# A change to a kernel

A Trainium2 kernel in raw Bass. Each change is traced through the code before it is run; then its result is given, and at the end why.

## The inputs

From the reference program:

~~~python
kernel_name = 'mk_metaformer_d1_conv_nhwc128_r4_08b6ea'
~~~

The reference program's inputs, by name, type and shape:

~~~text
x: float32 [1, 128, 128, 32]
L0_conv_Z_mask_row: float32 [1, 128, 128]
L0_conv_ln1_w: float32 [32]
L0_conv_ln1_b: float32 [32]
L0_conv_lrp_w: float32 [64, 32]
L0_conv_lrp_b: float32 [64]
L0_conv_gate_w: float32 [64, 32]
L0_conv_gate_b: float32 [64]
L0_conv_og_w: float32 [32, 32]
L0_conv_og_b: float32 [32]
L0_conv_ln2_w: float32 [32]
L0_conv_ln2_b: float32 [32]
L0_conv_op_w: float32 [32, 32]
L0_conv_out_bias: float32 [32]
L0_ffn_router_w: float32 [32, 8]
L0_ffn_router_b: float32 [8]
L0_ffn_expert_w: float32 [8, 32, 32]
L0_ffn_expert_b: float32 [8, 32]
~~~

## The kernel

This version passes the check below. Parts that the changes do not touch are left out, as marked.

~~~python
from contextlib import ExitStack
import concourse.bass as bass
from concourse import mybir
P = 128
N = 128
C = 32
E = 8
R = P // C
F1 = 4 * C
G = 8
JG = N // G
W = JG * C
CH = JG // R
PARTS = 3
KW = R * PARTS * E
LN_C_EPS = 1e-6
LN_EPS = 1e-5
ALU = mybir.AluOpType
ACT = mybir.ActivationFunctionType
F32 = mybir.dt.float32
BF16 = mybir.dt.bfloat16
AX_X = mybir.AxisListType.X
EARLY = [("w1", R * F1), ("b1", R * F1), ("ln1_w", 1), ("ln1_b", 1), ("centre", P), ("mean", P), ("ident", P),
         ("mask", N)]
LATE = [("w4", R * 2 * C), ("router", R * E), ("expert", 2 * C), ("expert_b", 2 * C), ("ln2_w", 1), ("ln2_b", 1),
        ("og_b", R * C), ("out_b", C), ("router_b", E), ("part", PARTS), ("sel", 2 * R * P), ("prio", E)]
def columns(parts):
    at, out = 0, {}
    for name, width in parts:
        out[name] = (at, width)
        at += width
    return out, at
def bass_metaformer(nc, x_k, x_i, early, late, out):
    ecol, EW = columns(EARLY)
    lcol, LW = columns(LATE)
    with ExitStack() as ctx:
        def sb(name, width, dt=F32):
            return ctx.enter_context(nc.sbuf_tensor(name, [P, width], dt))
        def sem(name):
            return ctx.enter_context(nc.semaphore(name))
        def grid(ap, inner=C):
            return ap.rearrange("p (j c) -> p j c", c=inner)
        ps = ctx.enter_context(nc.psum_tensor("ps", [P, 8, 512], F32))
        xk = sb("xk", N * C)
        xi = sb("xi", N * C)
# ... lines 46 to 48 left out
        x1 = xk
        x1F = lr[:, 0:N * C]
        x1c = lr[:, N * C:2 * N * C]
        early_sb = sb("early_sb", EW)
        late_sb = sb("late_sb", LW)
        ering = sb("ering", 2 * W)
        fring = sb("fring", 2 * W)
# ... lines 56 to 58 left out
        nmean, ssum, std, rstd = (stats[:, n * N:(n + 1) * N] for n in range(4))
# ... lines 60 to 70 left out
        w4in = sb("w4in", R * 2 * C)
        cb = sb("cb", C)
        rcm = sb("rcm", R * (C + E))
        selb = sb("selb", 2 * R * P, BF16)
        logit = sb("logit", N * E)
        tk = [sb(f"tk{n}", N * E) for n in range(3)]
        pair = sb("pair", 4 * N)
        w3 = sb("w3", N * PARTS * E, BF16)
        w3F = sb("w3F", N * N // R, BF16)
        xrep = sb("xrep", R * W)
        def ecp(name):
            a, w = ecol[name]
            return early_sb[:, a:a + w]
        def lcp(name):
            a, w = lcol[name]
            return late_sb[:, a:a + w]
        ident = ecp("ident")
        mask = ecp("mask")
        centre = ecp("centre")
# ... lines 90 to 99 left out
        s_var = sem("variance_ready")
        s_std = sem("std_ready")
# ... lines 102 to 135 left out
            ("candidates_marked", "candidates_ranked", "logit_difference_ready", "probabilities_ready",
             "remainder_ready", "part_ready"))
        s_rstd1 = sem("mixer_rstd_ready")
        s_var5 = sem("x1_variance_ready")
        s_std5 = sem("x1_std_ready")
        s_wt = sem("weights_transposed")
        s_wf = sem("w3F_ready")
        s_xh = sem("xhat_ready")
        s_rep = sem("xhat_replicated")
        s_xr = sem("xrep_ready")
        s_wb = sem("weights_spread")
        s_pr = sem("products_ready")
        s_y = sem("experts_summed")
        s_yf = sem("result_F_ready")
        s_bk = sem("result_transposed")
        s_o = sem("result_T_ready")
        s_out = [sem(f"out_stored{n}") for n in range(2)]
        s_rstd = sem("rstd_ready")
        block = ctx.enter_context(nc.Block())
        SPREAD = [2, 3, 6, 7]
        def prod(slot, n):
            return (tri, triF)[slot][:, n * W:(n + 1) * W]
        def xhat4(slot):
            return xi[:, slot * R * W:(slot + 1) * R * W]
        def w3part(n, part):
            return w3[:, :].rearrange("p (h j n e) -> p h j n e", h=2, n=PARTS, e=E)[:, n, :, part, :]
        yF = sq
        ident_b = sb("ident_b", P, BF16)
        def wait(eng, semaphore, value):
            if not isinstance(value, int) or value > 0:
                eng.wait_ge(semaphore, value)
        def groups(eng, body):
            body(0, 0)
            body(1, 1)
            with eng.Fori(1, G // 2) as turn:
                body(turn * 2, 0)
                body(turn * 2 + 1, 1)
        def ahead(eng, first, then):
            first(0, 0)
            first(1, 1)
            then(0, 0)
            first(2, 0)
            then(1, 1)
            with eng.Fori(1, G // 2 - 1) as turn:
                first(turn * 2 + 1, 1)
                then(turn * 2, 0)
                first(turn * 2 + 2, 0)
                then(turn * 2 + 1, 1)
            first(G - 1, 1)
            then(G - 2, 0)
            then(G - 1, 1)
        def far_ahead(eng, first, then):
            for g in range(2):
                first(g + 2, g)
                then(g, g)
            with eng.Fori(1, G // 2 - 1) as turn:
                for n in range(2):
                    first(turn * 2 + (n + 2), n)
                    then(turn * 2 + n, n)
            then(G - 2, 0)
            then(G - 1, 1)
        def between(eng, before, first, after):
            first(0, 0)
            before(0, 0)
            first(1, 1)
            after(0, 0)
            before(1, 1)
            first(2, 0)
            after(1, 1)
            with eng.Fori(1, G // 2 - 1) as turn:
                for n in range(2):
                    before(turn * 2 + n, n)
                    first(turn * 2 + (n + 1), 1 - n)
                    after(turn * 2 + n, n)
            before(G - 2, 0)
            first(G - 1, 1)
            after(G - 2, 0)
            before(G - 1, 1)
            after(G - 1, 1)
        QJ = N // 4
        HN = N // 2
        X1_LAG = 2
        def centre_quarter(eng, n):
            v = grid(xk[:, n * QJ * C:(n + 1) * QJ * C])
            m = nmean[:, n * QJ:(n + 1) * QJ].unsqueeze(2).broadcast_to([P, QJ, C])
            return eng.tensor_tensor(v, v, m, ALU.add)
        def half(slot, p):
            b = 4 * slot + 2 * p
            return ps[:, b:b + 2, :].rearrange("p b (r f) -> p (b r) f", f=F1)
        @block.sync
        def _(sp):
            QW = N * C // 4
            for n in range(4):
                sp.dma_start(xk[:, n * QW:(n + 1) * QW], x_k[:, n * QW:(n + 1) * QW]).then_inc(s_xk[n], 16)
                if n == 1:
                    sp.dma_start(early_sb[:, :], early).then_inc(s_early, 16)
            sp.dma_start(late_sb[:, :], late).then_inc(s_late, 16)
            sp.dma_start(xi[:, :], x_i).then_inc(s_xi, 16)
            def store(g, slot):
                sp.wait_ge(s_o, g + 1)
                sp.dma_start(out[:, bass.ds(g * W, W)], ering[:, slot * W:(slot + 1) * W])\
                    .then_inc(s_out[slot], 16)
            groups(sp, store)
            for stored in s_out:
                sp.wait_ge(stored, 16 * G // 2)
        @block.gpsimd
        def _(pool):
            pool.memset(ones_b[:, :], 1.0).then_inc(s_ones, 1)
            pool.memset(ones_f[:, :], 1.0).then_inc(s_ones, 1)
            for n in (1, 2):
                pool.wait_ge(s_mean, n)
                centre_quarter(pool, n).then_inc(s_cent[n], 1)
            def masked(g, slot):
                for p in range(2):
                    pool.wait_ge(s_gate, 2 * g + (p + 1))
                    v = grid(gates[:, (2 * slot + p) * W:(2 * slot + p + 1) * W], 2 * C)
                    m = mask[:, bass.ds(g * JG + 8 * p, 8)].unsqueeze(2).broadcast_to([P, 8, 2 * C])
                    pool.tensor_tensor(v, v, m, ALU.mult).then_inc(s_gm, 1)
            groups(pool, masked)
            pool.wait_ge(s_xi, 16)
            pool.wait_ge(s_trs, 4)
            pool.wait_ge(s_trd, 4)
            def residual(g, slot):
                pool.tensor_tensor(xi[:, bass.ds(g * W, W)], xi[:, bass.ds(g * W, W)],
                                   tri[:, bass.ds(g * W, W)], ALU.add).then_inc(s_res, 1)
            groups(pool, residual)
            def shifted(g, slot):
                pool.wait_ge(s_u1, g + 1)
                v = grid(sq[:, slot * W:(slot + 1) * W])
                pool.tensor_tensor(v, v, cb[:, :].unsqueeze(1).broadcast_to([P, JG, C]), ALU.add)\
                    .then_inc(s_u2, 1)
            groups(pool, shifted)
            for n in range(2):
                for at in (0, 2):
                    v = grid(tk[at][:, n * HN * E:(n + 1) * HN * E], E)
                    pool.wait_ge(s_cand[n], at // 2 + 1)
                    pool.tensor_tensor(v, v, lcp("prio").unsqueeze(1).broadcast_to([P, HN, E]),
                                       ALU.mult).then_inc(s_rank[n], 1)
            pool.wait_ge(s_rstd, 2)
            def xhat(g, slot):
                wait(pool, s_rep, 4 * g - 4)
                pool.tensor_tensor(xhat4(slot).rearrange("p (j e c) -> p j e c", e=R, c=C),
                                   grid(x1c)[:, bass.ds(g * JG, JG), :].unsqueeze(2).broadcast_to([P, JG, R, C]),
                                   rstd[:, bass.ds(g * JG, JG)].unsqueeze(2).unsqueeze(3).broadcast_to([P, JG, R, C]),
                                   ALU.mult).then_inc(s_xh, 1)
            groups(pool, xhat)
        @block.scalar
        def _(act):
            def square_quarter(n):
                act.wait_ge(s_cent[n], 1)
                wait(act, s_sum, n - 1)
                act.activation(gates[:, (n % 2) * QJ * C:(n % 2 + 1) * QJ * C], xk[:, n * QJ * C:(n + 1) * QJ * C],
                               ACT.Square).then_inc(s_sq, 1)
            def root(n, ready, done, count):
                act.wait_ge(ready, count)
                act.activation(std[:, n * HN:(n + 1) * HN], ssum[:, n * HN:(n + 1) * HN], ACT.Sqrt).then_inc(done, 1)
            for n in range(2):
                square_quarter(2 * n)
                square_quarter(2 * n + 1)
                root(n, s_var, s_std, n + 1)
            def evacuate(g, slot):
                act.wait_ge(s_tp, g + 1)
                act.activation(fring[:, slot * W:(slot + 1) * W], ps[:, 4 * slot, :], ACT.Copy, bias=1.0).then_inc(s_xT, 1)
            def gate(p):
                def body(g, slot):
                    act.wait_ge(s_proj, 2 * g + (p + 1))
                    act.activation(grid(gates[:, (2 * slot + p) * W:(2 * slot + p + 1) * W], 2 * C),
                                   half(slot, p)[:, :, 0:2 * C], ACT.Sigmoid).then_inc(s_gate, 1)
                return body
            between(act, gate(0), evacuate, gate(1))
            for b in range(0, 8, 2):
                act.wait_ge(s_tri, b + 1)
                act.activation(grid(tri[:, :])[:, :, 4 * b:4 * b + 4].rearrange("p j c -> p c j"),
                               ps[:, b, :].rearrange("p (c j) -> p c j", c=4), ACT.Copy).then_inc(s_trs, 1)
            def triF_copy(g, slot):
                act.wait_ge(s_t4, g + 1)
                act.activation(triF[:, bass.ds(g * W, W)], ps[:, slot, :], ACT.Copy).then_inc(s_f4, 1)
            def square4(g, slot):
                act.wait_ge(s_c4, g + 1)
                wait(act, s_v4, g - 1)
                act.activation(gates[:, slot * W:(slot + 1) * W], ps[:, 2 + slot, :], ACT.Square).then_inc(s_q4, 1)
            ahead(act, triF_copy, square4)
            for n in range(2):
                root(n, s_var, s_std, 3 + n)
            def out_gate(g, slot):
                act.wait_ge(s_go, g + 1)
                wait(act, s_u3, g - 1)
                act.activation(grid(gates[:, slot * W:(slot + 1) * W]),
                               grid(ps[:, 4 + 2 * slot, :]),
                               ACT.Sigmoid).then_inc(s_gs, 1)
            def x1F_copy(g, slot):
                act.wait_ge(s_t5, g + 1)
                act.activation(x1F[:, g * W:(g + 1) * W], ps[:, slot, :], ACT.Copy).then_inc(s_f5, 1)
            rc = ps[:, 2:4, 0:2 * R * (C + E)].rearrange("p b (j f) -> p b j f", f=C + E)
            def square5(g, slot):
                act.wait_ge(s_c5, g + 1)
                act.activation(x1c[:, g * W:(g + 1) * W].rearrange("p (b j c) -> p b j c", b=2, c=C),
                               rc[:, :, :, 0:C], ACT.Copy).then_inc(s_l5, 1)
                act.activation(logit[:, g * JG * E:(g + 1) * JG * E].rearrange("p (b j c) -> p b j c", b=2, c=E),
                               rc[:, :, :, C:C + E], ACT.Copy).then_inc(s_l5, 1)
                wait(act, s_v5, g - 1)
                act.activation(gates[:, (2 + slot) * W:(3 + slot) * W].rearrange("p (b j c) -> p b j c", b=2, c=C),
                               rc[:, :, :, 0:C], ACT.Square).then_inc(s_q5, 1)
# ... lines 339 to 348 left out
            def probabilities(n):
                lo, hi = n * HN, (n + 1) * HN
                act.wait_ge(s_diff[n], 1)
                act.activation(pair[:, 2 * N + lo:2 * N + hi], pair[:, N + lo:N + hi], ACT.Sigmoid,
                               scale=-1.0).then_inc(s_prob[n], 1)
                act.activation(pair[:, 3 * N + lo:3 * N + hi], pair[:, N + lo:N + hi], ACT.Sigmoid)\
                   .then_inc(s_prob[n], 1)
            def round_part(n, part):
                act.wait_ge(s_rem[n], part + 1)
                act.activation(w3part(n, part), grid(tk[0][:, n * HN * E:(n + 1) * HN * E], E),
                               ACT.Copy).then_inc(s_part[n], 1)
            def w3F_copy(g):
                act.wait_ge(s_wt, g + 1)
                act.activation(w3F[0:KW, g * W:(g + 1) * W], ps[0:KW, g % 2, 0:W // 2].bitcast(BF16),
                               ACT.Copy).then_inc(s_wf, 1)
            probabilities(0)
            round_part(0, 0)
            round_part(0, 1)
            probabilities(1)
            round_part(0, 2)
            for g in range(G // 2):
                w3F_copy(g)
            for part in range(PARTS):
                round_part(1, part)
            for g in range(G // 2, G):
                w3F_copy(g)
            def replicate(g, slot):
                for r in range(R):
                    act.wait_ge(s_rep, 4 * g + (r + 1))
                    wait(act, s_pr, 8 * g + (2 * r - 6))
                    act.activation(xrep[:, r * W:(r + 1) * W], ps[:, r % 2, :], ACT.Copy, bias=1.0).then_inc(s_xr, 1)
            def result(g, slot, stored):
                act.wait_ge(s_bk, g + 1)
                wait(act, s_out[slot], 16 * stored)
                act.activation(ering[:, slot * W:(slot + 1) * W], ps[:, 4 + slot, :], ACT.Copy).then_inc(s_o, 1)
            replicate(0, 0)
            replicate(1, 1)
            replicate(2, 0)
            result(0, 0, 0)
            replicate(3, 1)
            result(1, 1, 0)
            with act.Fori(2, G // 2) as turn:
                for n in range(2):
                    replicate(turn * 2 + n, n)
                    result(turn * 2 + (n - 2), n, turn - 1)
            result(G - 2, 0, G // 2 - 1)
            result(G - 1, 1, G // 2 - 1)
        @block.tensor
        def _(pe):
            pe.wait_ge(s_lnb, 1)
            pe.matmul(ps[:, 7, :], lnb[:, :], ecp("w1"), start=True, stop=False)
            pe.matmul(ps[:, 7, :], centre, w1in[:, :], start=False, stop=True).then_inc(s_brow, 1)
            pe.wait_ge(s_w1, 1)
            def turn_x(g, slot):
                pe.wait_ge(s_xs, g + 1)
                wait(pe, s_lr, 2 * g - 3)
                for q in range(CH):
                    t = pe.transpose(ps[:, 4 * slot, q * P:(q + 1) * P],
                                     ering[:, slot * W + q * P:slot * W + (q + 1) * P], ident)
                t.then_inc(s_tp, 1)
            def project(p):
                def body(g, slot):
                    if p == 0:
                        pe.wait_ge(s_xT, g + 1)
                    else:
                        wait(pe, s_lr, 2 * g - 2)
                    for q in range(2 * p, 2 * p + 2):
                        m = pe.matmul(ps[:, 4 * slot + q, :], fring[:, slot * W + q * P:slot * W + (q + 1) * P],
                                      w1[:, :], start=True, stop=True)
                    m.then_inc(s_proj, 1)
                return body
            between(pe, project(0), turn_x, project(1))
            pe.wait_ge(s_lr, 2 * G)
            for c in range(C):
                m = pe.matmul(ps[:, c // 4, (c % 4) * N:(c % 4 + 1) * N], lr[:, c * N:(c + 1) * N],
                              lr[:, (C + c) * N:(C + c + 1) * N], start=True, stop=True)
                if c % 4 == 3:
                    m.then_inc(s_tri, 1)
            def turn_tri(g):
                for q in range(CH):
                    t = pe.transpose(ps[:, g % 2, q * P:(q + 1) * P], tri[:, g * W + q * P:g * W + (q + 1) * P], ident)
                t.then_inc(s_t4, 1)
            def centre_tri(g):
                pe.wait_ge(s_f4, g + 1)
                if g >= 2:
                    pe.wait_ge(s_q4, g - 1)
                for q in range(CH):
                    m = pe.matmul(ps[:, 2 + g % 2, q * P:(q + 1) * P], triF[:, g * W + q * P:g * W + (q + 1) * P],
                                  centre, start=True, stop=True)
                m.then_inc(s_c4, 1)
            pe.wait_ge(s_trs, 4)
# ... lines 440 to 447 left out
            pe.wait_ge(s_lnb, 2)
            pe.matmul(ps[:, 4, 0:R * 2 * C], lnb[:, :], lcp("w4"), start=True, stop=True).then_inc(s_brow, 1)
            pe.matmul(ps[:, 5, 0:R * 2 * C], centre, w4in[:, :], start=True, stop=True).then_inc(s_brow, 1)
            pe.matmul(ps[:, 6, 0:R * E], centre, lcp("router"), start=True, stop=True).then_inc(s_brow, 1)
            pe.matmul(ps[:, 7, 0:2 * C], centre, lcp("expert"), start=True, stop=True).then_inc(s_brow, 1)
            pe.wait_ge(s_w4, 1)
            def gate_update(g):
                if g >= 2:
                    pe.wait_ge(s_gs, g - 1)
                    pe.wait_ge(s_u1, g - 1)
                for q in range(CH):
                    chunk = triF[:, g * W + q * P:g * W + (q + 1) * P]
                    cols = slice(q * P, (q + 1) * P)
                    pe.matmul(ps[:, 4 + 2 * (g % 2), cols], chunk, w4[:, 0:P], start=True, stop=False)
                    pe.matmul(ps[:, 4 + 2 * (g % 2), cols], ones_b[:, :], bias4[:, :], start=False, stop=True)
                    m = pe.matmul(ps[:, 5 + 2 * (g % 2), cols], chunk, w4[:, P:2 * P], start=True, stop=True)
                m.then_inc(s_go, 1)
            def turn_x1(g):
                pe.wait_ge(s_x1, g + 1)
                for q in range(CH):
                    t = pe.transpose(ps[:, g % 2, q * P:(q + 1) * P], x1[:, g * W + q * P:g * W + (q + 1) * P], ident)
                t.then_inc(s_t5, 1)
            def centre_x1(g):
                pe.wait_ge(s_f5, g + 1)
                wait(pe, s_q5, g)
                if g == 0:
                    pe.wait_ge(s_q4, G)
                for q in range(CH):
                    m = pe.matmul(ps[:, 2 + q // 2, (q % 2) * R * (C + E):(q % 2 + 1) * R * (C + E)],
                                  x1F[:, g * W + q * P:g * W + (q + 1) * P], rcm[:, :], start=True, stop=True)
                m.then_inc(s_c5, 1)
            for t in range(G + X1_LAG + 1):
                if t < G:
                    gate_update(t)
                if X1_LAG <= t < G + X1_LAG:
                    g = t - X1_LAG
                    wait(pe, s_f5, g - 1)
                    turn_x1(g)
                if t > X1_LAG:
                    centre_x1(t - X1_LAG - 1)
            for g in range(G):
                if g % (G // 2) == 0:
                    pe.wait_ge(s_part[g // (G // 2)], PARTS)
                if g >= 2:
                    pe.wait_ge(s_wf, g - 1)
                for q in range(CH):
                    n = g * CH + q
                    t = pe.transpose(ps[0:KW, g % 2, q * P // 2:(q + 1) * P // 2].bitcast(BF16),
                                     w3[:, n * KW:(n + 1) * KW], ident_b[:, :])
                t.then_inc(s_wt, 1)
            pe.wait_ge(s_wf, G)
            pe.wait_ge(s_q5, G)
            def spread(g, slot, r):
                if r == 0:
                    pe.wait_ge(s_xh, g + 1)
                wait(pe, s_xr, 4 * g + (r - 1))
                for q in range(CH):
                    at = (q * R + r) * P
                    t = pe.transpose(ps[:, r % 2, q * P:(q + 1) * P], xhat4(slot)[:, at:at + P], ident)
                t.then_inc(s_rep, 1)
                for h in range(2):
                    n = 2 * r + h
                    wait(pe, s_pr, 8 * g + (n - 3))
                    pe.matmul(ps[:, SPREAD[n % 4], :], selb[0:KW, (r * 2 + h) * P:(r * 2 + h + 1) * P],
                              w3F[0:KW, bass.ds(g * W, W)], start=True, stop=True).then_inc(s_wb, 1)
            def sum_experts(g, slot, h):
                if h == 0:
                    wait(pe, s_o, g - 1)
                    pe.wait_ge(s_pr, 8 * g + 8)
                for r in range(R):
                    m = pe.matmul(ps[C * r:C * r + C, 4 + slot, :], wexp[:, h * C:(h + 1) * C],
                                  prod(slot, 2 * r + h), start=(h == 0), stop=(h == 1))
                if h == 1:
                    m.then_inc(s_y, 1)
            def turn_back(g, slot):
                pe.wait_ge(s_yf, g + 1)
                for q in range(CH):
                    t = pe.transpose(ps[:, 4 + slot, q * P:(q + 1) * P],
                                     yF[:, slot * W + q * P:slot * W + (q + 1) * P], ident)
                t.then_inc(s_bk, 1)
            def step(g, slot, sums, backs):
                spread(g, slot, 0)
                spread(g, slot, 1)
                if sums:
                    sum_experts(g - 1, 1 - slot, 0)
                spread(g, slot, 2)
                if sums:
                    sum_experts(g - 1, 1 - slot, 1)
                spread(g, slot, 3)
                if backs:
                    turn_back(g - 2, slot)
            step(0, 0, False, False)
            step(1, 1, True, False)
            step(2, 0, True, True)
            step(3, 1, True, True)
            with pe.Fori(2, G // 2) as turn:
                for n in range(2):
                    step(turn * 2 + n, n, True, True)
            turn_back(G - 2, 0)
            sum_experts(G - 1, 1, 0)
            sum_experts(G - 1, 1, 1)
            turn_back(G - 1, 1)
        @block.vector
        def _(dve):
            steps = [0]
            def link(ins):
                steps[0] += 1
                ins.then_inc(s_dve, 1)
                dve.wait_ge(s_dve, steps[0])
            def over(small, n, inner):
                return small.unsqueeze(2).broadcast_to([P, n, inner])
            def split_selected(value, other, part, to):
                sel = lcp("part")
                link(dve.tensor_copy(part, value))
                link(dve.tensor_scalar(other, part, sel[:, 0:1], None, ALU.mult))
                link(dve.tensor_tensor(value, value, part, ALU.subtract))
                link(dve.tensor_copy(part, value))
                link(dve.scalar_tensor_tensor(out=other, in0=part, scalar=sel[:, 1:2], in1=other,
                                              op0=ALU.mult, op1=ALU.add))
                link(dve.tensor_tensor(value, value, part, ALU.subtract))
                link(dve.tensor_copy(part, value))
                link(dve.scalar_tensor_tensor(out=to, in0=part, scalar=sel[:, 2:3], in1=other,
                                              op0=ALU.mult, op1=ALU.add))
            def sum_quarter(n):
                dve.wait_ge(s_xk[n], 16)
                link(dve.tensor_reduce(ssum[:, n * QJ:(n + 1) * QJ], grid(xk[:, n * QJ * C:(n + 1) * QJ * C]),
                                       AX_X, ALU.add))
                m = dve.tensor_scalar(nmean[:, n * QJ:(n + 1) * QJ], ssum[:, n * QJ:(n + 1) * QJ], -1.0 / C, None,
                                      ALU.mult)
                if n in (1, 2):
                    m.then_inc(s_mean, 1)
                else:
                    link(m)
                    centre_quarter(dve, n).then_inc(s_cent[n], 1)
            def sum_squares(n):
                dve.wait_ge(s_sq, n + 1)
                dve.tensor_reduce(ssum[:, n * QJ:(n + 1) * QJ], grid(gates[:, (n % 2) * QJ * C:(n % 2 + 1) * QJ * C]),
                                  AX_X, ALU.add).then_inc(s_sum, 1)
            def variance(n, scale, shift, done):
                link(dve.tensor_scalar(half_of(ssum, n), half_of(ssum, n), scale, shift, ALU.mult, ALU.add))
                dve.engine_nop().then_inc(done, 1)
            def half_of(stat, n):
                return stat[:, n * HN:(n + 1) * HN]
            def normaliser(n, ready, count, done):
                dve.wait_ge(ready, count)
                dve.reciprocal(half_of(rstd, n), half_of(std, n)).then_inc(done, 1)
                dve.wait_ge(done, count)
            sum_quarter(0)
            sum_quarter(1)
            dve.wait_ge(s_early, 16)
            link(dve.tensor_scalar(w1in[:, :], ecp("w1"), ecp("ln1_w"), None, ALU.mult))
            dve.tensor_scalar(lnb[:, :], ecp("mean"), ecp("ln1_b"), None, ALU.mult).then_inc(s_lnb, 1)
            sum_quarter(2)
            sum_squares(0)
            sum_quarter(3)
            sum_squares(1)
            first_norm = ((1.0 + LN_EPS) / C, LN_C_EPS * LN_EPS)
            dve.wait_ge(s_sum, 2)
            variance(0, *first_norm, s_var)
            dve.wait_ge(s_brow, 1)
            dve.scalar_tensor_tensor(out=w1[:, :], in0=ecp("b1"), scalar=1.0 / C, in1=ps[:, 7, :],
                                     op0=ALU.mult, op1=ALU.add).then_inc(s_w1, 1)
            normaliser(0, s_std, 1, s_rstd1)
            def scaled(g, slot):
                wait(dve, s_tp, g - 1)
                dve.tensor_tensor(grid(ering[:, slot * W:(slot + 1) * W]), grid(xk[:, :])[:, bass.ds(g * JG, JG), :],
                                  over(rstd[:, bass.ds(g * JG, JG)], JG, C), ALU.mult).then_inc(s_xs, 1)
            def gated(g, slot):
                for p in range(2):
                    dve.wait_ge(s_gm, 2 * g + (p + 1))
                    dve.tensor_tensor(lr[:, :].rearrange("p (f i) -> p i f", i=N)[:, bass.ds(g * JG + 8 * p, 8), :],
                                      half(slot, p)[:, :, 2 * C:4 * C],
                                      grid(gates[:, (2 * slot + p) * W:(2 * slot + p + 1) * W], 2 * C),
                                      ALU.mult).then_inc(s_lr, 1)
            scaled(0, 0)
            scaled(1, 1)
            sum_squares(2)
            sum_squares(3)
            dve.wait_ge(s_sum, 4)
# ... lines 627 to 637 left out
            for b in range(1, 8, 2):
                dve.wait_ge(s_tri, b + 1)
                dve.tensor_copy(grid(tri[:, :])[:, :, 4 * b:4 * b + 4].rearrange("p j c -> p c j"),
                                ps[:, b, :].rearrange("p (c j) -> p c j", c=4)).then_inc(s_trd, 1)
            def sums(squares, done, at):
                def body(g, slot):
                    dve.wait_ge(squares, g + 1)
                    dve.tensor_reduce(ssum[:, bass.ds(g * JG, JG)], grid(gates[:, (at + slot) * W:(at + slot + 1) * W]),
                                      AX_X, ALU.add).then_inc(done, 1)
                return body
# ... lines 648 to 662 left out
            def update(g, slot):
                dve.wait_ge(s_go, g + 1)
                wait(dve, s_x1, g - 1)
                dve.tensor_tensor(grid(sq[:, slot * W:(slot + 1) * W]),
                                  grid(ps[:, 5 + 2 * slot, :]),
                                  over(rstd[:, bass.ds(g * JG, JG)], JG, C), ALU.mult).then_inc(s_u1, 1)
            def close(g, slot):
                dve.wait_ge(s_u2, g + 1)
                dve.wait_ge(s_gs, g + 1)
                v = sq[:, slot * W:(slot + 1) * W]
                dve.tensor_tensor(v, v, gates[:, slot * W:(slot + 1) * W], ALU.mult).then_inc(s_u3, 1)
                dve.wait_ge(s_res, g + 1)
                dve.wait_ge(s_u3, g + 1)
                dve.tensor_tensor(x1[:, bass.ds(g * W, W)], v, xi[:, bass.ds(g * W, W)], ALU.add).then_inc(s_x1, 1)
            def sums5(g):
                sums(s_q5, s_v5, 2)(g, g % 2)
# ... lines 679 to 685 left out
            def of(tile, n, inner=E):
                return tile[:, n * HN * inner:(n + 1) * HN * inner]
            def each(tile, n):
                return grid(of(tile, n), E)
            best, gap, p1, p2 = (pair[:, n * N:(n + 1) * N] for n in range(4))
            top = ssum
            first, rest, second = tk
            def candidates(values, largest, to, n):
                link(dve.tensor_reduce(of(largest, n, 1), each(values, n), AX_X, ALU.max))
                dve.tensor_tensor(each(to, n), each(values, n), over(of(largest, n, 1), HN, E),
                                  ALU.is_equal).then_inc(s_cand[n], 1)
            def pick(to, n, count):
                dve.wait_ge(s_rank[n], count)
                link(dve.tensor_reduce(of(top, n, 1), each(to, n), AX_X, ALU.max))
                link(dve.tensor_tensor(each(to, n), each(to, n), over(of(top, n, 1), HN, E), ALU.is_equal))
            def first_candidates(n):
                link(dve.tensor_tensor(each(logit, n), each(logit, n), over(half_of(rstd, n), HN, E), ALU.mult))
                link(dve.tensor_tensor(each(logit, n), each(logit, n),
                                       lcp("router_b").unsqueeze(1).broadcast_to([P, HN, E]), ALU.add))
                candidates(logit, best, first, n)
            def second_candidates(n):
                pick(first, n, 1)
                link(dve.scalar_tensor_tensor(out=of(rest, n), in0=of(first, n), scalar=-1e30, in1=of(logit, n),
                                              op0=ALU.mult, op1=ALU.add))
                candidates(rest, gap, second, n)
                dve.wait_ge(s_cand[n], 2)
                dve.tensor_tensor(of(gap, n, 1), of(gap, n, 1), of(best, n, 1), ALU.subtract).then_inc(s_diff[n], 1)
            def weigh(n):
                dve.wait_ge(s_prob[n], 2)
                link(dve.tensor_tensor(each(first, n), each(first, n), over(of(p1, n, 1), HN, E), ALU.mult))
                link(dve.tensor_tensor(each(second, n), each(second, n), over(of(p2, n, 1), HN, E), ALU.mult))
                dve.tensor_tensor(of(first, n), of(first, n), of(second, n), ALU.add).then_inc(s_rem[n], 1)
            def remainder(n, part):
                dve.wait_ge(s_part[n], part + 1)
                dve.tensor_tensor(each(first, n), each(first, n), w3part(n, part), ALU.subtract).then_inc(s_rem[n], 1)
            dve.wait_ge(s_v5, G // 2)
            variance(0, 1.0 / C, LN_EPS, s_var5)
# ... lines 723 to 735 left out
            remainder(0, 0)
            second_candidates(1)
            remainder(0, 1)
            pick(second, 1, 2)
            weigh(1)
            remainder(1, 0)
            remainder(1, 1)
            def products(g, slot):
                wait(dve, s_y, g - 1)
                for r in range(R):
                    dve.wait_ge(s_xr, 4 * g + (r + 1))
                    for h in range(2):
                        n = 2 * r + h
                        dve.wait_ge(s_wb, 8 * g + (n + 1))
                        dve.tensor_tensor(prod(slot, n), ps[:, SPREAD[n % 4], :], xrep[:, r * W:(r + 1) * W],
                                          ALU.mult).then_inc(s_pr, 1)
            def add_x1(g, slot):
                dve.wait_ge(s_y, g + 1)
                wait(dve, s_bk, g - 1)
                dve.tensor_tensor(yF[:, slot * W:(slot + 1) * W], ps[:, 4 + slot, :],
                                  x1F[:, bass.ds(g * W, W)], ALU.add).then_inc(s_yf, 1)
            ahead(dve, products, add_x1)
_OUT = ((1, N, N, C), "float32")
def kernel(**inputs):
    import numpy as _np
    import concourse.bacc as _bacc
    from concourse import mybir as _mybir
    from concourse.bass_utils import run_bass_kernel_spmd as _run
    a = {k.replace("L0_conv_", "").replace("L0_ffn_", ""): _np.asarray(v) for k, v in inputs.items()}
    f32 = a["x"].dtype
    def blocks(m):
        out = _np.zeros((R, m.shape[0], R, m.shape[1]), f32)
        for r in range(R):
            out[r, :, r, :] = m
        return out.reshape(R * m.shape[0], R * m.shape[1])
    def rows(v, times=1):
        return _np.tile(v, times)[None, :].repeat(P, axis=0)
    def column(v):
        return _np.tile(v, R)[:, None]
    ident = _np.eye(P, dtype=f32)
# ... lines 776 to 783 left out
    fields = {
        "w1": blocks(_np.concatenate([a["gate_w"].T, a["lrp_w"].T], axis=1)),
        "b1": blocks(_np.tile(_np.concatenate([a["gate_b"], a["lrp_b"]]), (C, 1))),
# ... lines 787 to 805 left out
    args = [nc.dram_tensor(n, v.shape, _mybir.dt.from_np(v.dtype), kind="ExternalInput").ap()
            for n, v in arrays.items()]
    out = nc.dram_tensor("out_0", (N, N * C), _mybir.dt.from_np(_np.dtype(_OUT[1])), kind="ExternalOutput").ap()
# ... lines 809 to 812 left out
~~~

## The check

Each version is built for the chip and then run in the instruction-level simulator with its race detector on. The run must end, and the outputs must be finite and agree with the reference within bounds. A version can fail by a data race, a semaphore race, a deadlock, NaN or inf, wrong values, a read of memory that it has not written, or a refusal by the build. The simulator fills memory that was never written with NaN and refuses most reads of bytes that still belong to an earlier tile. The race detector takes semaphore waits and drains, with what follows from them, as order. Queue order serves between TensorE's matmuls and transposes, except in the row-tile case below; on another engine it does not order a compute instruction's write after an earlier compute instruction's read, whatever the distance. It also counts as data races, when nothing orders them, two engines on one PSUM bank and 32-partition quadrant, reads included; two matmuls from different row tiles of one tiling mode into one bank and quadrant; and two Pool instructions in which different Q7 cores both read or both write the same 16 partitions, the cores being counted from each operand's start partition. A wait on an engine's compute instruction covers its earlier compute instructions. Most reads of SBUF or PSUM bytes last written under another tensor's name are refused, padding included.

## Change 1, to the kernel above

~~~diff
--- before.py
+++ after.py
@@ -77,7 +77,7 @@
         pair = sb("pair", 4 * N)
         w3 = sb("w3", N * PARTS * E, BF16)
         w3F = sb("w3F", N * N // R, BF16)
-        xrep = sb("xrep", R * W)
+        wcopy = sb("wcopy", 2 * W)
         def ecp(name):
             a, w = ecol[name]
             return early_sb[:, a:a + w]
@@ -142,21 +142,32 @@
         s_wf = sem("w3F_ready")
         s_xh = sem("xhat_ready")
         s_rep = sem("xhat_replicated")
-        s_xr = sem("xrep_ready")
+        s_xr = [[sem(f"replicated{slot}_{r}") for r in range(R)] for slot in range(2)]
+        s_xf = sem("xhat_F_ready")
+        s_wc = sem("spread_weights_copied")
+        s_pp = sem("pool_products_ready")
         s_wb = sem("weights_spread")
         s_pr = sem("products_ready")
         s_y = sem("experts_summed")
         s_yf = sem("result_F_ready")
         s_bk = sem("result_transposed")
         s_o = sem("result_T_ready")
-        s_out = [sem(f"out_stored{n}") for n in range(2)]
+        s_out = sem("out_stored")
         s_rstd = sem("rstd_ready")
         block = ctx.enter_context(nc.Block())
         SPREAD = [2, 3, 6, 7]
         def prod(slot, n):
             return (tri, triF)[slot][:, n * W:(n + 1) * W]
-        def xhat4(slot):
-            return xi[:, slot * R * W:(slot + 1) * R * W]
+        POOL_N = [0, 4]
+        VECTOR_N = [n for n in range(2 * R) if n not in POOL_N]
+        VECTOR_UP_TO = [sum(n <= 2 * r + 1 for n in VECTOR_N) for r in range(R)]
+        POOL_UP_TO = [sum(n <= 2 * r + 1 for n in POOL_N) for r in range(R)]
+        def xrep(slot, r):
+            at = (slot * R + r) * W
+            return xi[:, at:at + W]
+        def replicated(g, slot):
+            return g * (8 * R) + (2 - slot) * 8 * R
+        xF = ering
         def w3part(n, part):
             return w3[:, :].rearrange("p (h j n e) -> p h j n e", h=2, n=PARTS, e=E)[:, n, :, part, :]
         yF = sq
@@ -195,7 +206,6 @@
             then(G - 2, 0)
             then(G - 1, 1)
         def between(eng, before, first, after):
-            first(0, 0)
             before(0, 0)
             first(1, 1)
             after(0, 0)
@@ -231,13 +241,17 @@
                     sp.dma_start(early_sb[:, :], early).then_inc(s_early, 16)
             sp.dma_start(late_sb[:, :], late).then_inc(s_late, 16)
             sp.dma_start(xi[:, :], x_i).then_inc(s_xi, 16)
-            def store(g, slot):
-                sp.wait_ge(s_o, g + 1)
-                sp.dma_start(out[:, bass.ds(g * W, W)], ering[:, slot * W:(slot + 1) * W])\
-                    .then_inc(s_out[slot], 16)
-            groups(sp, store)
-            for stored in s_out:
-                sp.wait_ge(stored, 16 * G // 2)
+            for g in range(G):
+                slot = g % 2
+                sp.wait_ge(s_xf, g + 1)
+                for r in range(R):
+                    if g >= 2:
+                        sp.wait_ge(s_pr, 6 * (g - 2) + VECTOR_UP_TO[r])
+                        sp.wait_ge(s_pp, 2 * (g - 2) + POOL_UP_TO[r])
+                    to = xrep(slot, r)
+                    for e in range(R):
+                        sp.dma_start(to[C * e:C * e + C, :], xF[C * r:C * r + C, slot * W:(slot + 1) * W])\
+                            .then_inc(s_xr[slot][r], 16)
         @block.gpsimd
         def _(pool):
             pool.memset(ones_b[:, :], 1.0).then_inc(s_ones, 1)
@@ -273,12 +287,20 @@
                                        ALU.mult).then_inc(s_rank[n], 1)
             pool.wait_ge(s_rstd, 2)
             def xhat(g, slot):
-                wait(pool, s_rep, 4 * g - 4)
-                pool.tensor_tensor(xhat4(slot).rearrange("p (j e c) -> p j e c", e=R, c=C),
-                                   grid(x1c)[:, bass.ds(g * JG, JG), :].unsqueeze(2).broadcast_to([P, JG, R, C]),
-                                   rstd[:, bass.ds(g * JG, JG)].unsqueeze(2).unsqueeze(3).broadcast_to([P, JG, R, C]),
+                wait(pool, s_rep, g - 1)
+                pool.tensor_tensor(grid(fring[:, slot * W:(slot + 1) * W]), grid(x1c)[:, bass.ds(g * JG, JG), :],
+                                   rstd[:, bass.ds(g * JG, JG)].unsqueeze(2).broadcast_to([P, JG, C]),
                                    ALU.mult).then_inc(s_xh, 1)
-            groups(pool, xhat)
+            def products(g, slot):
+                wait(pool, s_y, g - 1)
+                for a, n in enumerate(POOL_N):
+                    pool.wait_ge(s_wc, 2 * g + (a + 1))
+                    pool.wait_ge(s_xr[slot][n // 2], replicated(g, slot))
+                    pool.tensor_tensor(prod(slot, n), wcopy[:, a * W:(a + 1) * W], xrep(slot, n // 2),
+                                       ALU.mult).then_inc(s_pp, 1)
+            xhat(0, 0)
+            xhat(1, 1)
+            far_ahead(pool, xhat, products)
         @block.scalar
         def _(act):
             def square_quarter(n):
@@ -289,13 +311,16 @@
             def root(n, ready, done, count):
                 act.wait_ge(ready, count)
                 act.activation(std[:, n * HN:(n + 1) * HN], ssum[:, n * HN:(n + 1) * HN], ACT.Sqrt).then_inc(done, 1)
-            for n in range(2):
-                square_quarter(2 * n)
-                square_quarter(2 * n + 1)
-                root(n, s_var, s_std, n + 1)
             def evacuate(g, slot):
                 act.wait_ge(s_tp, g + 1)
                 act.activation(fring[:, slot * W:(slot + 1) * W], ps[:, 4 * slot, :], ACT.Copy, bias=1.0).then_inc(s_xT, 1)
+            square_quarter(0)
+            square_quarter(1)
+            root(0, s_var, s_std, 1)
+            square_quarter(2)
+            evacuate(0, 0)
+            square_quarter(3)
+            root(1, s_var, s_std, 2)
             def gate(p):
                 def body(g, slot):
                     act.wait_ge(s_proj, 2 * g + (p + 1))
@@ -372,27 +397,48 @@
                 round_part(1, part)
             for g in range(G // 2, G):
                 w3F_copy(g)
-            def replicate(g, slot):
+            def xF_copy(g, slot):
+                act.wait_ge(s_rep, g + 1)
                 for r in range(R):
-                    act.wait_ge(s_rep, 4 * g + (r + 1))
-                    wait(act, s_pr, 8 * g + (2 * r - 6))
-                    act.activation(xrep[:, r * W:(r + 1) * W], ps[:, r % 2, :], ACT.Copy, bias=1.0).then_inc(s_xr, 1)
-            def result(g, slot, stored):
+                    wait(act, s_xr[slot][r], replicated(g - 2, slot))
+                act.activation(xF[:, slot * W:(slot + 1) * W], ps[:, slot, :], ACT.Copy, bias=1.0).then_inc(s_xf, 1)
+            def weights_copy(g, a):
+                act.wait_ge(s_wb, 8 * g + (POOL_N[a] + 1))
+                wait(act, s_pp, 2 * g + (a - 1))
+                act.activation(wcopy[:, a * W:(a + 1) * W], ps[:, SPREAD[0], :], ACT.Copy).then_inc(s_wc, 1)
+            def result(g, slot):
                 act.wait_ge(s_bk, g + 1)
-                wait(act, s_out[slot], 16 * stored)
-                act.activation(ering[:, slot * W:(slot + 1) * W], ps[:, 4 + slot, :], ACT.Copy).then_inc(s_o, 1)
-            replicate(0, 0)
-            replicate(1, 1)
-            replicate(2, 0)
-            result(0, 0, 0)
-            replicate(3, 1)
-            result(1, 1, 0)
-            with act.Fori(2, G // 2) as turn:
+                act.activation(x1[:, bass.ds(g * W, W)], ps[:, 4 + slot, :], ACT.Copy).then_inc(s_o, 1)
+            def store(g):
+                act.wait_ge(s_o, g + 2)
+                act.dma_start(out[:, bass.ds(g * W, W)], x1[:, bass.ds(g * W, W)]).then_inc(s_out, 16)
+            def step(g, slot, ahead_too, back, stored):
+                weights_copy(g, 0)
+                if ahead_too:
+                    xF_copy(g + 2, slot)
+                weights_copy(g, 1)
+                if back:
+                    result(g - 2, slot)
+                if stored:
+                    store(g - 3)
+            act.sem_inc(s_o, 1)
+            xF_copy(0, 0)
+            xF_copy(1, 1)
+            step(0, 0, True, False, False)
+            step(1, 1, True, False, False)
+            step(2, 0, True, True, False)
+            step(3, 1, True, True, True)
+            with act.Fori(2, G // 2 - 1) as turn:
                 for n in range(2):
-                    replicate(turn * 2 + n, n)
-                    result(turn * 2 + (n - 2), n, turn - 1)
-            result(G - 2, 0, G // 2 - 1)
-            result(G - 1, 1, G // 2 - 1)
+                    step(turn * 2 + n, n, True, True, True)
+            step(G - 2, 0, False, True, True)
+            step(G - 1, 1, False, True, True)
+            store(G - 3)
+            result(G - 2, 0)
+            store(G - 2)
+            result(G - 1, 1)
+            store(G - 1)
+            act.wait_ge(s_out, 16 * G)
         @block.tensor
         def _(pe):
             pe.wait_ge(s_lnb, 1)
@@ -417,6 +463,7 @@
                                       w1[:, :], start=True, stop=True)
                     m.then_inc(s_proj, 1)
                 return body
+            turn_x(0, 0)
             between(pe, project(0), turn_x, project(1))
             pe.wait_ge(s_lr, 2 * G)
             for c in range(C):
@@ -497,23 +544,27 @@
                 t.then_inc(s_wt, 1)
             pe.wait_ge(s_wf, G)
             pe.wait_ge(s_q5, G)
+            def turn_xhat(g, slot):
+                pe.wait_ge(s_xh, g + 1)
+                wait(pe, s_xf, g - 1)
+                for q in range(CH):
+                    t = pe.transpose(ps[:, slot, q * P:(q + 1) * P],
+                                     fring[:, slot * W + q * P:slot * W + (q + 1) * P], ident)
+                t.then_inc(s_rep, 1)
             def spread(g, slot, r):
-                if r == 0:
-                    pe.wait_ge(s_xh, g + 1)
-                wait(pe, s_xr, 4 * g + (r - 1))
-                for q in range(CH):
-                    at = (q * R + r) * P
-                    t = pe.transpose(ps[:, r % 2, q * P:(q + 1) * P], xhat4(slot)[:, at:at + P], ident)
-                t.then_inc(s_rep, 1)
                 for h in range(2):
                     n = 2 * r + h
-                    wait(pe, s_pr, 8 * g + (n - 3))
-                    pe.matmul(ps[:, SPREAD[n % 4], :], selb[0:KW, (r * 2 + h) * P:(r * 2 + h + 1) * P],
+                    if n in POOL_N:
+                        wait(pe, s_wc, 2 * g + POOL_N.index(n))
+                    else:
+                        wait(pe, s_pr, 6 * g + (VECTOR_N.index(n) - 2))
+                    pe.matmul(ps[:, SPREAD[n % 4], :], selb[0:KW, n * P:(n + 1) * P],
                               w3F[0:KW, bass.ds(g * W, W)], start=True, stop=True).then_inc(s_wb, 1)
             def sum_experts(g, slot, h):
                 if h == 0:
-                    wait(pe, s_o, g - 1)
-                    pe.wait_ge(s_pr, 8 * g + 8)
+                    wait(pe, s_o, g)
+                    pe.wait_ge(s_pr, 6 * g + 6)
+                    pe.wait_ge(s_pp, 2 * g + 2)
                 for r in range(R):
                     m = pe.matmul(ps[C * r:C * r + C, 4 + slot, :], wexp[:, h * C:(h + 1) * C],
                                   prod(slot, 2 * r + h), start=(h == 0), stop=(h == 1))
@@ -525,24 +576,28 @@
                     t = pe.transpose(ps[:, 4 + slot, q * P:(q + 1) * P],
                                      yF[:, slot * W + q * P:slot * W + (q + 1) * P], ident)
                 t.then_inc(s_bk, 1)
-            def step(g, slot, sums, backs):
+            def step(g, slot, ahead_too, sums, backs):
                 spread(g, slot, 0)
                 spread(g, slot, 1)
                 if sums:
                     sum_experts(g - 1, 1 - slot, 0)
+                if ahead_too:
+                    turn_xhat(g + 2, slot)
                 spread(g, slot, 2)
                 if sums:
                     sum_experts(g - 1, 1 - slot, 1)
                 spread(g, slot, 3)
                 if backs:
                     turn_back(g - 2, slot)
-            step(0, 0, False, False)
-            step(1, 1, True, False)
-            step(2, 0, True, True)
-            step(3, 1, True, True)
-            with pe.Fori(2, G // 2) as turn:
+            turn_xhat(0, 0)
+            turn_xhat(1, 1)
+            step(0, 0, True, False, False)
+            step(1, 1, True, True, False)
+            with pe.Fori(1, G // 2 - 1) as turn:
                 for n in range(2):
-                    step(turn * 2 + n, n, True, True)
+                    step(turn * 2 + n, n, True, True, True)
+            step(G - 2, 0, False, True, True)
+            step(G - 1, 1, False, True, True)
             turn_back(G - 2, 0)
             sum_experts(G - 1, 1, 0)
             sum_experts(G - 1, 1, 1)
@@ -597,13 +652,13 @@
             dve.wait_ge(s_early, 16)
             link(dve.tensor_scalar(w1in[:, :], ecp("w1"), ecp("ln1_w"), None, ALU.mult))
             dve.tensor_scalar(lnb[:, :], ecp("mean"), ecp("ln1_b"), None, ALU.mult).then_inc(s_lnb, 1)
+            sum_squares(0)
             sum_quarter(2)
-            sum_squares(0)
-            sum_quarter(3)
             sum_squares(1)
             first_norm = ((1.0 + LN_EPS) / C, LN_C_EPS * LN_EPS)
             dve.wait_ge(s_sum, 2)
             variance(0, *first_norm, s_var)
+            sum_quarter(3)
             dve.wait_ge(s_brow, 1)
             dve.scalar_tensor_tensor(out=w1[:, :], in0=ecp("b1"), scalar=1.0 / C, in1=ps[:, 7, :],
                                      op0=ALU.mult, op1=ALU.add).then_inc(s_w1, 1)
@@ -742,13 +797,11 @@
             remainder(1, 1)
             def products(g, slot):
                 wait(dve, s_y, g - 1)
-                for r in range(R):
-                    dve.wait_ge(s_xr, 4 * g + (r + 1))
-                    for h in range(2):
-                        n = 2 * r + h
-                        dve.wait_ge(s_wb, 8 * g + (n + 1))
-                        dve.tensor_tensor(prod(slot, n), ps[:, SPREAD[n % 4], :], xrep[:, r * W:(r + 1) * W],
-                                          ALU.mult).then_inc(s_pr, 1)
+                for n in VECTOR_N:
+                    dve.wait_ge(s_xr[slot][n // 2], replicated(g, slot))
+                    dve.wait_ge(s_wb, 8 * g + (n + 1))
+                    dve.tensor_tensor(prod(slot, n), ps[:, SPREAD[n % 4], :], xrep(slot, n // 2),
+                                      ALU.mult).then_inc(s_pr, 1)
             def add_x1(g, slot):
                 dve.wait_ge(s_y, g + 1)
                 wait(dve, s_bk, g - 1)
~~~

### Trace

1. Hunks in diff order.
 - `xrep` (R*W) goes and `wcopy` (2*W) comes.
 - `s_xr` becomes eight semaphores [slot][r]. `s_xf`, `s_wc`, `s_pp` are added, and `s_out` becomes one semaphore.
 - `xrep(slot, r)` now lies in `xi`, and `xF = ering`.
 - `between` loses its leading `first(0, 0)`.
 - SP issues 16 replication DMAs per g in place of stores.
 - Pool writes xhat to `fring` and gains products for n = 0, 4.
 - ACT start: `evacuate(0, 0)` moves between squares 2 and 3.
 - ACT tail: xF copy, weight copies (bank 2), result into `x1`, stores.
 - PE: `turn_x(0, 0)` explicit, `turn_xhat` (banks 0/1), new spread and sum waits.
 - DVE: start reordered, products for six n.

2. Space and sizes. `wcopy` is 4 KiB per partition against 8 KiB for `xrep`, so the total falls. `xrep(1, 3)` ends at 8*512 = 4096 = the width of `xi`.

3. Is the replicated layout the old one? The old transpose of chunk q*R+r gave partition e*C+c the value of pixel j = q*R+r. The new transpose of chunk q of `fring` gives partition r*C+c that same pixel's channel c. The DMA copies `xF[C*r:C*r + C]` to `to[C*e:C*e + C]` for four e. The contents are equal. `bias=1.0` is kept in `xF_copy`, so the +1 is kept.

4. DVE/ACT start. Could the new order block?
 - DVE: `sum_squares(0)` needs s_sq 1, from square 0 after s_cent[0], issued earlier. `sum_squares(1)` needs s_sq 2, which needs Pool's centre of quarter 1 after s_mean 1, also issued.
 - `variance(0)` releases root(0); `sum_quarter(3)` follows, then w1, the normaliser, `scaled(0,0)`.
 - ACT: square 2 needs s_cent[2] (s_mean 2) and s_sum 1. `evacuate(0,0)` needs s_tp 1, from `turn_x(0,0)`, from s_xs 1, from root(0) done before. Square 3 needs s_cent[3] and s_sum 2.
 - DVE's `sum_squares(3)` comes after both scaled calls, so no cycle.
 - `ssum` quarter 1 is rewritten after s_sq 2, which follows s_mean. Quarter 0's read was linked. `evacuate` touches fring and bank 0 only, and `project(0)` waits s_xT.

5. Other users of `between`: the printed ones are ACT and PE, and both issue their (0,0) explicitly now. DVE's lines 627 to 637 are left out; `far_ahead` fits its `scaled(0,0)`, `scaled(1,1)` prologue, but this is not shown.

6. Counts on `s_xr`. Four DMAs give 64 per g. `replicated`: g=0 slot 0 gives 64, g=1 slot 1 gives 32+32=64, g=2 gives 128, g=7 gives 224+32=256 = 4*64. For `xF_copy(0)` and `(1)`, `replicated(g - 2)` is 0, skipped. The DMA page of the Trainium skill warns that DMAs sharing a semaphore make partial counts meaningless; here every wait asks for the full 64k. Can generation g+2 increment before a wait of g passes? SP waits s_pr 6g + VECTOR_UP_TO = [1,3,4,6] and s_pp 2g + [1,1,2,2], which cover every product reading that r, each issued after its wait. ACT's own wait precedes s_xf. Closed.

7. First overwrite of `xi`. The last earlier readers are DVE `close` calls. s_x1 reaches PE in `turn_x1`; PE later transposes xhat, s_rep reaches ACT and s_xf reaches SP. `ering` was last read by `turn_x` on PE, before s_rep, so `xF_copy(0)` is ordered too. `xF_copy(g)` waits all four r of g-2, so no DMA still reads that slot.

8. `fring`. Pool's xhat(0) follows `s_rstd`, long after PE's projections, through the s_proj, s_gate, s_lr chain and DVE. xhat(2) waits s_rep 1, xhat(7) waits 6: transpose g-2 done. Every printed toucher is covered.

9. Banks 0/1. `turn_xhat(0)` follows s_wf = G. `turn_xhat(g)` waits s_xf g-1, meaning copy g-2 has read the slot.

10. Spread banks. n=0 and 4 use bank 2. The n=0 matmul waits s_wc 2g, n=4 waits 2g+1: the previous copy each time. VECTOR_N = [1,2,3,5,6,7] uses 3,6,7,3,6,7, and index i waits 6g+i-2, exactly the use three earlier. ACT reads 2 while DVE reads 3, 6, 7, so the collision rule of the PSUM page is respected. At g=0, banks 2/3 are freed by s_q5 = G; 6/7 through s_x1, after s_gs and update.

11. `wcopy` and products. `weights_copy(g,0)` waits s_pp 2g-1, `(g,1)` waits 2g: Pool's matching product of g-1. Pool waits s_wc 2g+1 and 2g+2 before reading. Overwriting `prod(slot)` waits s_y g-1, i.e. sum g-2. `sum_experts` waits 6g+6 and 2g+2. Operands on Pool are all SBUF fp32. At first use, tri's Pool reader `residual` is ordered through s_res, s_x1 and s_rstd.

12. `s_o`. `act.sem_inc(s_o, 1)` offsets by one, so result(g) brings it to g+2. `store(g)` waits g+2. `sum_experts(g)` waits g, result g-2, as bank 4+slot needs. In PE's loop at turn 1, sum 1 waits 1, met by the sequencer increment alone, since result(0) needs `turn_back(0)`, later on PE.

13. Deadlock, first trip. PE: turn_xhat 0, 1, spread(0,0), (0,1) without blocking (i-2 ≤ 0). turn_xhat(2) needs xhat(2) (s_rep 1) and s_xf 1. ACT: copies 0, 1, `weights_copy(0,0)`, then `xF_copy(2)` needs s_rep 3. PE then spreads n=4 after s_wc 1. n=5 needs s_pr 1, from DVE after the g=0 DMAs, which wait only for s_xf. It moves.

14. Middle trip g=4. n=0 needs s_wc 8 from ACT step 3. `sum_experts(3)` needs s_pr 24, s_pp 8 and s_o 3 (result 1, ACT step 3, from turn_back(1) in PE step 3). turn_xhat(6) needs Pool xhat(6), queued after product 3. `xF_copy(6)` needs s_xr 192, whose DMAs need products 2. result(2) needs turn_back(2), the end of PE step 4, which needs DVE add(2), after products(3). No edge returns to a later instruction.

15. Last trip. ACT steps 6 and 7 give results 4, 5 and stores 3, 4, then store 5, result 6, store 6, result 7, store 7: eight stores, 16*8 = 128 awaited. PE's tail sum 7 waits s_o 7 = result 5. The xF copies run 0 to 7, and Pool's `far_ahead` reaches xhat(7) and products 7.

16. `result` writes `x1`; its old reader `turn_x1` is on PE before s_bk, and each store reads its own columns after s_o. ACT may issue this plain DMA (HWDGE).

17. Weighing: no fault was met. The riskiest new access is the DMA overwrite of `xrep(slot, r)`, closed by `sp.wait_ge(s_pp, 2 * (g - 2) + POOL_UP_TO[r])` with its s_pr partner. The remaining risk is in the left-out DVE lines. The forecast is a pass.

Verdict before the run: it passes the check (chance of passing: 86 in 100).

### Result

The version passed the check.

## Why change 1 passed

A near version was refused by the build:

~~~text
AssertionError: Cannot rearrange SBTensorHandle or PSumTensorHandle across different partitions
  line 235, in bass_metaformer: @block.sync
  line 258, in _: groups(sp, replicate)
  line 179, in groups: body(0, 0)
  line 255, in replicate: sp.dma_start(xrep(slot, r).rearrange("(e d) n -> e d n", d=C),
~~~

From that version to this one:

~~~diff
--- before.py
+++ after.py
@@ -167,5 +167,5 @@
             return xi[:, at:at + W]
         def replicated(g, slot):
-            return g * 8 + (2 - slot) * 8
+            return g * (8 * R) + (2 - slot) * 8 * R
         xF = ering
         def w3part(n, part):
@@ -242,19 +242,15 @@
             sp.dma_start(late_sb[:, :], late).then_inc(s_late, 16)
             sp.dma_start(xi[:, :], x_i).then_inc(s_xi, 16)
-            def replicate(g, slot):
-                by_vector = [6 * g + (VECTOR_UP_TO[r] - 12) for r in range(R)]
-                by_pool = [2 * g + (POOL_UP_TO[r] - 4) for r in range(R)]
-                copied = g + 1
-                if not isinstance(g, int):
-                    by_vector, by_pool = [sp.snap(v) for v in by_vector], [sp.snap(v) for v in by_pool]
-                    copied = sp.snap(copied)
-                sp.wait_ge(s_xf, copied)
+            for g in range(G):
+                slot = g % 2
+                sp.wait_ge(s_xf, g + 1)
                 for r in range(R):
-                    wait(sp, s_pr, by_vector[r])
-                    wait(sp, s_pp, by_pool[r])
-                    sp.dma_start(xrep(slot, r).rearrange("(e d) n -> e d n", d=C),
-                                 xF[C * r:C * r + C, slot * W:(slot + 1) * W].unsqueeze(0).broadcast_to([R, C, W]))\
-                        .then_inc(s_xr[slot][r], 16)
-            groups(sp, replicate)
+                    if g >= 2:
+                        sp.wait_ge(s_pr, 6 * (g - 2) + VECTOR_UP_TO[r])
+                        sp.wait_ge(s_pp, 2 * (g - 2) + POOL_UP_TO[r])
+                    to = xrep(slot, r)
+                    for e in range(R):
+                        sp.dma_start(to[C * e:C * e + C, :], xF[C * r:C * r + C, slot * W:(slot + 1) * W])\
+                            .then_inc(s_xr[slot][r], 16)
         @block.gpsimd
         def _(pool):
~~~

The weakest place is the replication of 32 partitions of `xF` into four partition blocks of `xrep(slot, r)`. The near version asked for it in one DMA, with `rearrange("(e d) n -> e d n", d=C)` on the destination. The build refused: "Cannot rearrange SBTensorHandle or PSumTensorHandle across different partitions". That rule comes from the message. The Trainium skill's DMA page gives the hardware side: a later dim of an SBUF-side pattern does not step partitions.

This version issues `sp.dma_start(to[C * e:C * e + C, :], xF[C * r:C * r + C, ...])` for four `e`, each a plain partition slice.

Each (g, r) then adds 4*16 = 64 to `s_xr[slot][r]`, and `replicated` was scaled with it: 64, 64, 128, up to 256 at g=7. The near formula gives 16 at g=0, which the first DMA, or parts of several, could meet; four DMAs with that count were not run.

Full-count waits are sound because `sp.wait_ge(s_pr, 6 * (g - 2) + VECTOR_UP_TO[r])` and its `s_pp` partner hold generation g of each r until both engines have finished the products of generation g-2 that read that r, and those products follow their own `s_xr` waits. The refused build never tested that ordering.

The trace in hindsight. The forecast was right. Step 6 decided it: four DMAs of 16 against `replicated`, recounted as 64, 64, 128 and 256, with VECTOR_UP_TO [1,3,4,6] and POOL_UP_TO [1,1,2,2]. Step 3 matched the partition slices to the old layout, but the trace never tested whether the DMA destination is a legal partition pattern, the point on which the near version fell.

Step 5 named DVE lines left out, the prologue of its `far_ahead` use; the pass settles that doubt, and step 17 repeats it. The deadlock walks of steps 13 to 15 agree with the run.

To carry over. When one broadcast DMA into SBUF is split into several partition-sliced DMAs on one semaphore, check that each destination is a plain partition slice, that every wait asks for the full sum of increments, and that the next generation into the same buffer cannot start before the products that read the last, each after its own wait, have finished.
